# A change to a kernel

A Trainium2 kernel in raw Bass. Each change is traced through the code before it is run; then its result is given, and at the end why.

## The inputs

From the reference program:

~~~python
kernel_name = 'mk_xattn_ffn_d2_seqx_r8_c143a3'
~~~

The reference program's inputs, by name, type and shape:

~~~text
x: float32 [2, 256, 128]
ctx_1024: float32 [2, 512, 128]
mask_BxS2_bf1: bool [2, 512]
L0_xattn_Wq: float32 [128, 128]
L0_xattn_Wk: float32 [128, 128]
L0_xattn_Wv: float32 [128, 128]
L0_xattn_Wo: float32 [128, 128]
L0_xattn_bo: float32 [128]
L0_ffn_W_router: float32 [128, 8]
L0_ffn_b_router: float32 [8]
L0_ffn_W1: float32 [8, 128, 512]
L0_ffn_b1: float32 [8, 512]
L0_ffn_W2: float32 [8, 512, 128]
L0_ffn_b2: float32 [8, 128]
L1_xattn_cos: float32 [512, 32]
L1_xattn_sin: float32 [512, 32]
L1_xattn_ln_lat_g: float32 [128]
L1_xattn_ln_lat_b: float32 [128]
L1_xattn_ln_ctx_g: float32 [128]
L1_xattn_ln_ctx_b: float32 [128]
L1_xattn_Wq: float32 [128, 1024]
L1_xattn_Wkv: float32 [128, 2048]
L1_xattn_Wo: float32 [1024, 128]
L1_xattn_bo: float32 [128]
L1_ffn_weight: float32 [128, 128]
L1_ffn_bias: float32 [128]
~~~

## The kernel

This version passes the check below. Parts that the changes do not touch are left out, as marked.

~~~python
import math
from contextlib import ExitStack
import numpy as np
import concourse.bass as bass
from concourse import mybir
P = 128
B, S, S2, D = 2, 256, 512, 128
T, C = B * S, B * S2
TT, CT = T // P, C // P
QT, KT = S // P, S2 // P
H = 16
DK0 = D // H
DK1 = 64
HALF = DK1 // 2
PAIRS = H // 2
G = H // 4
E, FF, FT = 8, 4 * D, 4
NPART = 3
ROWS = NPART * NPART * DK0
MASK_ROW = ROWS
MAX_ROW = 96
NEG = 1.0e10
EPS = 1e-5
CLIP = 11.0
RING = 8
RING1 = 6
EARLY = 1
UNITS = B * H
ONE_ONE = float(np.uint32(0x3F803F80).view(np.float32))
MAGIC = 1.5 * 2.0 ** 23
def build(nc, a, out):
    f32, f32r, bf16, u8 = mybir.dt.float32, mybir.dt.float32r, mybir.dt.bfloat16, mybir.dt.uint8
    ALU, ACT, AX = mybir.AluOpType, mybir.ActivationFunctionType, mybir.AxisListType
    ctx = ExitStack()
    with ctx:
        def sb(name, shape, dt=f32):
            return ctx.enter_context(nc.sbuf_tensor(name, shape, dt))
        def over(name, shape, dt, offset):
            return nc.alloc_sbuf_tensor_at(name, shape, dt, offset=offset)
        def next_at():
            return (nc.sbuf_base + 31) // 32 * 32
        def sem(name):
            return ctx.enter_context(nc.semaphore(name))
        k_scr = nc.dram_tensor("k_scr", (B, NPART, P, S2), bf16, kind="Internal").ap()
        q_scr = nc.dram_tensor("q_scr", (B, NPART, P, S), bf16, kind="Internal").ap()
        m_scr = nc.dram_tensor("m_scr", (NPART, C), bf16, kind="Internal").ap()
        reg_k_at = next_at()
        reg_k = sb("reg_k", [P, 8192])
        Ks = reg_k[:, :].bitcast(bf16).rearrange("p (b h t) -> p b h t", b=B, h=H)
        kst0 = over("kst0", [P, H, S2], f32r, reg_k_at)
        reg_q = sb("reg_q", [P, 4096])
        Qs = reg_q[:, :].bitcast(bf16).rearrange("p (b h t) -> p b h t", b=B, h=H)
        rk1 = reg_q[:, :].rearrange("p (g h t) -> p g h t", g=G, h=2)
        wo1 = reg_q[:, 0:PAIRS * D].rearrange("p (a d) -> p a d", a=PAIRS)
        reg_p = sb("reg_p", [P, RING * 1024])
        prob = reg_p[:, :].rearrange("p (r n) -> p r n", r=RING)
        rot = reg_p[:, :].rearrange("p (r h w n) -> p r h w n", r=G, h=2, w=2)
        kround = reg_p[:, 6144:8192].rearrange("p (r n) -> p r n", r=4)
        qz = reg_p[:, 0:512].rearrange("p (t d) -> p t d", t=TT)
        qzb = reg_p[:, 512:768].bitcast(bf16).rearrange("p (t d) -> p t d", t=TT)
        qzT = reg_p[:, 768:1024].bitcast(bf16)
        reg_z = sb("reg_z", [P, 4096])
        kf = reg_z[:, 0:1024]
        qf = reg_z[:, 1024:1536]
        res = reg_z[:, 1536:2048]
# ... lines 66 to 78 left out
        wv1 = reg_p[:, 7168:8192]
        kst1 = [over(f"kst1_{i}", [P, H // 2, S2], f32r, at) for i, at in enumerate((w1_at, w2_at))]
        v1 = sb("v1", [P, CT, H * DK1])
        v0 = sb("v0", [P, CT, H, DK0 + 1])
        ctx_tok = sb("ctx_tok", [P, CT, D])
        wq1 = ctx_tok[:, :, :].rearrange("p c d -> p (c d)")
        ctxT = sb("ctxT", [P, C])
        x = sb("x", [P, TT, D])
        xb = sb("xb", [P, TT, D])
        y = sb("y", [P, TT, D])
        yT = sb("yT", [P, T])
        l0w = sb("l0w", [P, 4, D])
        wk1_at = next_at()
        wk1 = sb("wk1", [P, 2 * G, P])
        sums = ctxT[:, :].rearrange("p (r q) -> p r q", r=4)
        half_sums = v0[:, :, :, :].rearrange("p c h d -> p (c h d)")[:, 0:2 * S].rearrange("p (k q) -> p k q", k=2)
        reg_r_at = next_at()
        reg_r = sb("reg_r", [P, 2 * S2])
        cosT, sinT = reg_r[:, 0:S2], reg_r[:, S2:2 * S2]
        qq = [over(f"qq{i}", [P, 2, 2 * S], f32r, at) for i, at in enumerate((wk1_at, reg_r_at))]
        maskb = sb("maskb", [P, C], u8)
        mask16 = sb("mask16", [16, C // 16], u8)
# ... lines 101 to 115 left out
        scr1 = sb("scr1", [P, 1])
        st = sb("st", [P, CT + TT, 6])
        mv = sb("mv", [P, CT + TT, 2])
        ve = sb("ve", [P, CT + TT])
        rstd = sb("rstd", [P, CT + TT])
        shift = sb("shift", [P, CT])
        nmax = sb("nmax", [P, 2 * B, QT * H // 2])
        maxres = sb("maxres", [H, P])
# ... lines 124 to 127 left out
        wT = rs1[0:E, :, :].rearrange("p r q -> p (r q)")
        oT0 = yT
        gt = sb("gt", [P, QT, E, E])
        eq = sb("eq", [P, QT, E, E])
# ... lines 132 to 138 left out
        st2 = [ctx.enter_context(nc.psum_tensor(f"st{i}", [P, 1024], f32)) for i in range(2)]
        b4, b5, b6, b7 = (ctx.enter_context(nc.psum_tensor(f"b{i}", [P, 512], f32)) for i in (4, 5, 6, 7))
        bank = [st2[0][:, 0:512], st2[0][:, 512:1024], st2[1][:, 0:512], st2[1][:, 512:1024],
                b4[:, :], b5[:, :], b6[:, :], b7[:, :]]
        in_x, in_w0, in_ctxT, in_mask, in_ctx, in_cols, in_wv, in_rope, in_wk, in_small, in_w1, in_w2, \
            in_wq, in_wo, in_wf = (sem("in_" + n) for n in (
                "x", "w0", "ctxT", "mask", "ctx", "cols", "wv", "rope", "wk", "small", "w1", "w2", "wq", "wo", "wf"))
        consts = sem("consts")
        pool_step = sem("pool_step")
        stats = sem("stats")
        pow_done = sem("pow_done")
        dve_step = sem("dve_step")
        normed = sem("normed")
        tr = sem("tr")
        k0_ps, q0_ps, v0_ps = sem("k0_ps"), sem("q0_ps"), sem("v0_ps")
        q0_f, v0_sb = sem("q0_f"), sem("v0_sb")
        parts = sem("parts")
        mparts = sem("mparts")
        scr_k, scr_q = sem("scr_k"), sem("scr_q")
        scr_m = sem("scr_m")
        stack = [sem(f"stack{b}") for b in range(B)]
        ctx_shift, ctx_normed = sem("ctx_shift"), sem("ctx_normed")
        ctxn = sem("ctxn")
        v1_ps, v1_sb = sem("v1_ps"), sem("v1_sb")
        mx_ps, mx_done = sem("mx_ps"), sem("mx_done")
        misc_ps, misc_done = sem("misc_ps"), sem("misc_done")
        mt_parts = sem("mt_parts")
        max_rows = [sem(f"max_rows{q}") for q in range(2 * B)]
        st_ps, st_exp = sem("st_ps"), sem("st_exp")
        clipped, summed = sem("clipped"), sem("summed")
        pv0, o0_sb = sem("pv0"), sem("o0_sb")
        yT_sb = sem("yT_sb")
        rt_lg, rt_ex, rt_w, x_b2 = sem("rt_lg"), sem("rt_ex"), sem("rt_w"), sem("x_b2")
        h_ps, h_sb, y_ps, y_acc = sem("h_ps"), sem("h_sb"), sem("y_ps"), sem("y_acc")
        rot_m, rkey_sb = sem("rot_m"), sem("rkey_sb")
        kh_sb, kl_sb = sem("kh_sb"), sem("kl_sb")
        kst_out = [[sem(f"kst{b}_out{i}") for i in range(2)] for b in range(B)]
        xbias, x_new = sem("xbias"), sem("x_new")
        q1_ps, qh_sb, ql_sb = sem("q1_ps"), sem("qh_sb"), sem("ql_sb")
        pv1, o1_sb = sem("pv1"), sem("o1_sb")
        sc_ps, sc_sb = sem("sc_ps"), sem("sc_sb")
        qz_sb, qz_ps, qzT_sb, f_ps, fin = (sem(n) for n in ("qz_sb", "qz_ps", "qzT_sb", "f_ps", "fin"))
        stored = sem("stored")
        block = ctx.enter_context(nc.Block())
        order = []
        maxima = [("mx", q, i) for q in range(2 * B) for i in range(H)]
        def next_maxima(n):
            for _ in range(min(n, len(maxima))):
                order.append(maxima.pop(0))
                if order[-1][2] == 1 and order[-1][1]:
                    order.append(("mt", order[-1][1] - 1))
            if order[-1][0] == "st" and ("mt", 2 * B - 1) not in order:
                order.append(("mt", 2 * B - 1))
        for n in range(EARLY, 2 * CT):
            next_maxima(2)
            order.append(("v1", n))
        tail = [[("t1", b * QT), ("t1", b * QT + 1), ("t2", b), ("wo", b), ("yt", b), ("rt", b), ("wt", b), ("b2", b)]
                for b in range(B)]
        left = list(tail[0])
        for u in range(UNITS):
            order.append(("st", u))
            next_maxima(1)
            if u > 4 and u % 4:
                order.append(("pv", u // 4 - 1, u % 4 - 1))
            next_maxima(1)
            if u > 4 and u % 4 == 3:
                order.append(("pv", u // 4 - 1, 3))
            if u >= H + 3 and left:
                order.append(left.pop(0))
        order += [("pv", 2 * G - 1, k) for k in range(KT)]
        order += left
        order.append(("hid", 0))
        left = list(tail[1])
        kp_at = {1: 0, 3: 1, 5: 2, 7: 3, 9: 4, 10: 5, 12: 6, 13: 7}
        for n in range(B * E):
            if n + 1 < B * E:
                order.append(("hid", n + 1))
            if n in kp_at:
                order.append(("kp", kp_at[n]))
            order.append(("yy", n))
            if kp_at.get(n - 1, G) < G:
                order.append(("ks", kp_at[n - 1]))
            if n < E:
                order.append(left.pop(0))
            if E - 1 <= n < E + 2:
                order.append(("ln1", 0, n - E + 1))
            if n == E + 2:
                order.append(("l1t", 0))
            if n >= B * E - 2:
                order.append(("q1", n - B * E + 2))
        for n in range(UNITS // 2):
            for e in range(2):
                order.append(("s1", 2 * n + e))
                if n == 0 and e == 0:
                    order.append(("ln1", 1, 0))
# ... lines 234 to 253 left out
        def key_parts(i):
            if i < G:
                return rot[:, i, :, 1, :], rot[:, i, :, 0, :]
            i -= G
            return kround[:, 2 * (i % 2):2 * (i % 2) + 2, :], rk1[:, i // 2 * 2:i // 2 * 2 + 2, i % 2, :]
        def stacked(b, h):
            return kst0[:, h, :] if b == 0 else kst1[h // (H // 2)][:, h % (H // 2), :]
        def stacked_half(b, g, j, part, half):
            r = part * DK1 + half * HALF
            if b == 0:
                return kst0[r:r + HALF, 4 * g + j:4 * g + j + 5:4, :].bitcast(f32)
            return kst1[g // 2][r:r + HALF, j:j + 5:4, :].bitcast(f32)
        @block.sync
        def _(sp):
            def load(dst, src, s):
                sp.dma_start(dst, src).then_inc(s, 16)
            load(x[:, :, :], a["x"].rearrange("t p d -> p t d"), in_x)
            load(ctxT[:, :], a["ctxT"], in_ctxT)
            load(l0w[:, :, :], a["l0w"].rearrange("n p d -> p n d"), in_w0)
            load(mask16[:, :], a["mask"].rearrange("a (p n) -> (a p) n", p=16), in_mask)
            load(maskb[:, :], a["mask"].broadcast_to([P, C]), in_mask)
            load(ctx_tok[:, :, :], a["ctx"].rearrange("t p d -> p t d"), in_ctx)
            load(wv1, a["wv1"], in_wv)
            for dst, name in ((bias0, "bias0"), (bias1, "bias1"), (bias2, "bias2"), (brow, "brow")):
# ... lines 278 to 282 left out
            for b in range(B):
                kp = kparts if b == 0 else kparts1
                qp = qparts if b == 0 else qparts1
                def stack_keys(i):
                    r = i * NPART * DK0
                    sp.dma_start(Ks[r:r + NPART * DK0, b, :, :],
                                 k_scr[b].rearrange("j (d h) t -> (j d) h t", h=H)).then_inc(stack[b], 16)
                def stack_queries(i):
                    for j in range(NPART):
                        r = (i * NPART + j) * DK0
                        sp.dma_start(Qs[r:r + DK0, b, :, :],
                                     q_scr[b, i].rearrange("(d h) t -> d h t", h=H)).then_inc(stack[b], 16)
# ... lines 295 to 314 left out
                sp.dma_start(Ks[MASK_ROW:MASK_ROW + NPART, b, :, :],
                             m_scr[:, None, b * S2:(b + 1) * S2].broadcast_to([NPART, H, S2])).then_inc(stack[b], 16)
            for q in range(4):
                load(cosT[32 * q:32 * q + 32, :], a["cosT"], in_rope)
# ... lines 319 to 346 left out
                    for j in range(4):
                        sp.dma_start(stacked_half(1, i // 2 * 2, j, part, i % 2),
                                     key_parts(G + i)[part][HALF * j:HALF * (j + 1), :, :]).then_inc(kst_out[1][i % 2], 16)
            for i in range(2):
                sp.wait_ge(kst_out[1][i], 16 * 8)
            sp.dma_start(wo1, a["wo1"].rearrange("(a p) d -> p a d", p=P)).then_inc(in_wo, 16)
            sp.wait_ge(fin, 1)
            sp.dma_start(out.rearrange("t p d -> p t d"), qz[:, :, :]).then_inc(stored, 16)
            sp.wait_ge(stored, 16)
        @block.gpsimd
        def _(pool):
            steps = [0]
            def link(ins):
                steps[0] += 1
                ins.then_inc(pool_step, 1)
                pool.wait_ge(pool_step, steps[0])
            nc.gpsimd.memset(mhalf[:, :], -0.5)
            nc.gpsimd.memset(ones[:, :], 1.0)
            nc.gpsimd.memset(onesb[:, :], 1.0)
            nc.gpsimd.memset(tri[:, :, :], 1.0)
            link(nc.gpsimd.memset(ident[:, :], 0.0))
            link(nc.gpsimd.affine_select(out=ident[:, :], in_=ident[:, :], compare_op=ALU.not_equal, fill=1.0,
                                         base=0, pattern=[[-1, P]], channel_multiplier=1))
            link(nc.gpsimd.tensor_copy(identb[:, :], ident[:, :]))
            nc.gpsimd.affine_select(out=tri[:, :, :], in_=tri[:, :, :], compare_op=ALU.is_ge, fill=0.0,
                                    base=-1, pattern=[[1, E], [-1, E]], channel_multiplier=0).then_inc(consts, 1)
            pool.wait_ge(consts, 1)
            powers = [0]
            def power(tiles, first=CT):
                powers[0] += 1
                pool.wait_ge(stats, powers[0])
                nc.gpsimd.tensor_tensor(rstd[:, first:first + tiles], ve[:, first:first + tiles],
                                        mhalf[:, :].broadcast_to([P, tiles]), ALU.pow).then_inc(pow_done, 1)
            link(nc.gpsimd.memset(reg_q[64:128, 0:2048], ONE_ONE))
            power(TT)
            pool.wait_ge(pow_done, 1)
            nc.gpsimd.memset(reg_k[64:128, 0:4096], 0.0).then_inc(consts, 1)
            pool.wait_ge(consts, 2)
            pool.wait_ge(in_mask, 32)
            link(nc.gpsimd.tensor_scalar(mval[:, 0, :], mask16[:, :], NEG, NEG, ALU.mult, ALU.subtract))
            link(nc.gpsimd.tensor_copy(mpart[:, 0, :], mval[:, 0, :]))
            link(nc.gpsimd.tensor_tensor(mval[:, 1, :], mval[:, 0, :], mpart[:, 0, :], ALU.subtract))
            link(nc.gpsimd.tensor_copy(mpart[:, 1, :], mval[:, 1, :]))
            nc.gpsimd.tensor_tensor(mpart[:, 2, :], mval[:, 1, :], mpart[:, 1, :], ALU.subtract).then_inc(mparts, 1)
            pool.wait_ge(mparts, 1)
            power(CT, 0)
            pool.wait_ge(pow_done, 2)
            link(nc.gpsimd.memset(v0[:, :, :, DK0:DK0 + 1], 1.0))
            link(nc.gpsimd.memset(reg_q[64:128, 2048:4096], ONE_ONE))
            nc.gpsimd.memset(reg_k[64:128, 4096:8192], 0.0).then_inc(consts, 1)
            pool.wait_ge(consts, 3)
            pool.wait_ge(in_small, 16 * 8)
            nc.gpsimd.tensor_tensor(xb[:, :, :], x[:, :, :], bias0[:, None, :].broadcast_to([P, TT, D]),
                                    ALU.add).then_inc(xbias, 1)
            for item in order:
                kind = item[0]
                if kind == "wo":
                    power(QT)
                elif kind == "ln1":
                    _, b, i = item
                    if i < 2:
                        power(QT)
                    if i != 1:
                        continue
                    pool.wait_ge(x_new, B + b + 1)
                    nc.gpsimd.tensor_tensor(xb[:, b * QT:(b + 1) * QT, :], x[:, b * QT:(b + 1) * QT, :],
                                            bias1[:, None, :].broadcast_to([P, QT, D]), ALU.add).then_inc(xbias, 1)
                elif kind == "kp":
                    n = item[1]
                    pool.wait_ge(rot_m, n + 1)
                    for half, op in ((0, ALU.subtract), (1, ALU.add)):
                        src = rot[:, n % G, half, :, :]
                        dst = src[:, 0, :] if n < G else rk1[:, n - G, half, :]
                        nc.gpsimd.tensor_tensor(dst, src[:, 0, :], src[:, 1, :], op).then_inc(rkey_sb, 1)
                elif kind == "s1":
                    u = item[1]
                    pool.wait_ge(clipped, u + 1)
                    if u:
                        pool.wait_ge(summed, u)
                    p4 = prob[:, u % RING1, :].rearrange("p (k q) -> p k q", k=KT)
                    link(nc.gpsimd.tensor_tensor(half_sums, p4[:, 0:2, :], p4[:, 2:4, :], ALU.add))
                    if u >= 4:
                        pool.wait_ge(pv1, (u - 4) // 2 + 1)
                    nc.gpsimd.tensor_tensor(sums[:, u % 4, :], half_sums[:, 0, :], half_sums[:, 1, :],
                                            ALU.add).then_inc(summed, 1)
                elif kind == "w1o":
                    b = item[1]
                    power(QT)
                    pool.wait_ge(x_new, 2 * B + b + 1)
                    nc.gpsimd.tensor_tensor(xb[:, b * QT:(b + 1) * QT, :], x[:, b * QT:(b + 1) * QT, :],
                                            bias2[:, None, :].broadcast_to([P, QT, D]), ALU.add).then_inc(xbias, 1)
        @block.scalar
        def _(act):
            def load(dst, src, s):
                act.dma_start(dst, src).then_inc(s, 16)
            load(lncol[:, :], a["lncol"], in_cols)
            def values(n):
                act.wait_ge(v1_ps, n + 1)
                nc.scalar.activation(v1[:, n // 2, 512 * (n % 2):512 * (n % 2) + 512], bank[n % 4],
                                     ACT.Copy).then_inc(v1_sb, 1)
            act.wait_ge(q0_ps, 1)
            nc.scalar.activation(qf, bank[6], ACT.Copy, scale=1.0 / math.sqrt(DK0)).then_inc(q0_f, 1)
            for i in range(2):
                act.wait_ge(v0_ps, i + 1)
                nc.scalar.activation(v0[:, 4 * i:4 * i + 4, :, 0:DK0],
                                     bank[2 + i].rearrange("p (c h d) -> p c h d", c=4, h=H),
                                     ACT.Copy).then_inc(v0_sb, 1)
            act.wait_ge(ctx_shift, 1)
            for c in range(CT):
                last = nc.scalar.activation(ctx_tok[:, c, :], ctx_tok[:, c, :], ACT.Identity, scale=rstd[:, c:c + 1],
                                            bias=shift[:, c:c + 1])
            last.then_inc(ctx_normed, 1)
            act.wait_ge(in_cols, 16)
            for i in range(2):
                act.wait_ge(tr, 2 + i)
                nc.scalar.activation(ctxT[:, 512 * i:512 * i + 512], bank[i], ACT.Identity,
                                     scale=lncol[:, 2:3], bias=lncol[:, 3:4]).then_inc(ctxn, 1)
            for n in range(EARLY):
                values(n)
            for item in order:
# ... lines 467 to 488 left out
                elif kind == "l1t":
                    b = item[1]
                    act.wait_ge(misc_ps, misc[item])
                    nc.scalar.activation(yT[:, b * S:(b + 1) * S], bank[7][:, 0:S], ACT.Identity,
                                         scale=lncol[:, 0:1], bias=lncol[:, 1:2]).then_inc(misc_done, 1)
                elif kind == "ks":
# ... lines 495 to 514 left out
                    nc.scalar.activation(prob[:, u % RING1, :], st2[u % 2][:, :], ACT.Exp,
                                         scale=DK1 ** -0.5).then_inc(st_exp, 1)
        @block.vector
        def _(dve):
            steps = [0]
            def link(ins):
                steps[0] += 1
                ins.then_inc(dve_step, 1)
                dve.wait_ge(dve_step, steps[0])
            norms = [0]
            def norm_stats(src, first, tiles, at=CT):
                for t in range(tiles):
                    last = nc.vector.bn_stats(st[:, at + t, :], src[:, first + t, :])
                link(last)
                for t in range(tiles):
                    last = nc.vector.bn_aggr(mv[:, at + t, :], st[:, at + t, :])
                link(last)
                nc.vector.tensor_scalar_add(ve[:, at:at + tiles], mv[:, at:at + tiles, 1], EPS).then_inc(stats, 1)
                norms[0] += 1
            def norm_apply(dst, src, first, tiles):
                dve.wait_ge(pow_done, norms[0])
                for t in range(tiles):
                    last = nc.vector.tensor_scalar(dst[:, first + t, :], src[:, first + t, :], mv[:, CT + t, 0:1],
                                                   rstd[:, CT + t:CT + t + 1], ALU.subtract, ALU.mult)
                last.then_inc(normed, 1)
            def layer_norm(dst, src, first, tiles):
                norm_stats(src, first, tiles)
                norm_apply(dst, src, first, tiles)
            def split(dst, src, tmp):
                link(nc.vector.tensor_copy(dst[0], src))
                link(nc.vector.tensor_tensor(tmp, src, dst[0], ALU.subtract))
                link(nc.vector.tensor_copy(dst[1], tmp))
                return nc.vector.tensor_tensor(dst[2], tmp, dst[1], ALU.subtract)
            def take(item):
                dve.wait_ge(misc_ps, misc[item])
            dve.wait_ge(in_x, 16)
            norm_stats(x, 0, TT)
            norm_apply(y, x, 0, TT)
            dve.wait_ge(in_mask, 32)
            for b in range(B):
                kp = kparts if b == 0 else kparts1
                qp = qparts if b == 0 else qparts1
                dve.wait_ge(k0_ps, b + 1)
                link(nc.vector.tensor_tensor(kf[:, b * S2:(b + 1) * S2], bank[4 + b],
                                             maskb[:, b * S2:(b + 1) * S2], ALU.mult))
                if b == 0:
                    dve.wait_ge(tr, 1)
                    nc.vector.tensor_copy(yT[:, :], bank[7]).then_inc(yT_sb, 1)
                split([kp[:, j, :] for j in range(NPART)], kf[:, b * S2:(b + 1) * S2], res).then_inc(parts, 1)
                if b == 0:
                    dve.wait_ge(q0_f, 1)
                dve.wait_ge(parts, 2 * b + 1)
                split([qp[:, j, :] for j in range(NPART)], qf[:, b * S:(b + 1) * S], res2).then_inc(parts, 1)
                dve.wait_ge(parts, 2 * b + 2)
                if b == 0:
                    dve.wait_ge(in_ctx, 16)
                    norm_stats(ctx_tok, 0, CT, at=0)
                    dve.wait_ge(pow_done, 2)
                    nc.vector.scalar_tensor_tensor(out=shift[:, :], in0=mv[:, 0:CT, 0], scalar=-1.0, in1=rstd[:, 0:CT],
                                                   op0=ALU.mult, op1=ALU.mult).then_inc(ctx_shift, 1)
            nc.vector.memset(bank[6], 0.0).then_inc(o0_sb, 1)
            mx = 0
            for item in order:
                kind = item[0]
                if kind == "mx":
                    _, q, i = item
                    mx += 1
                    dve.wait_ge(mx_ps, mx)
                    nc.vector.tensor_reduce(nmax[:, q, i:i + 1], bank[4 + mx % 2], AX.X, ALU.max,
                                            negate=True).then_inc(mx_done, 1)
                elif kind == "mt":
                    q = item[1]
                    take(item)
                    src = bank[7][0:H, 0:P]
                    dst = maxpart[:, q, :, :]
                    link(nc.vector.tensor_copy(dst[:, 0, :], src))
                    nc.vector.tensor_tensor(maxres[:, :], src, dst[:, 0, :], ALU.subtract).then_inc(misc_done, 1)
                    dve.wait_ge(misc_done, misc[item])
                    link(nc.vector.tensor_copy(dst[:, 1, :], maxres[:, :]))
                    nc.vector.tensor_tensor(dst[:, 2, :], maxres[:, :], dst[:, 1, :], ALU.subtract).then_inc(mt_parts, 1)
                elif kind == "pv" and item[2] == KT - 1:
                    g = item[1]
                    dve.wait_ge(pv0, g + 1)
                    if g == 0:
                        dve.wait_ge(stack[1], 16 * 14)
                    nc.vector.tensor_copy(o0[:, g, :], bank[6][:, 0:S]).then_inc(o0_sb, 1)
                elif kind == "t1":
                    t = item[1]
                    take(item)
                    o = bank[7].rearrange("p (h c) -> p h c", h=H)
                    link(nc.vector.reciprocal(rs0[:, t, :], o[:, :, DK0]))
                    nc.vector.tensor_tensor(on0[:, t, :, :], o[:, :, 0:DK0],
                                            rs0[:, t, :, None].broadcast_to([P, H, DK0]), ALU.mult).then_inc(misc_done, 1)
                elif kind == "t2":
                    b = item[1]
                    take(item)
                    nc.vector.tensor_copy(oT0[:, b * S:(b + 1) * S], bank[7][:, 0:S]).then_inc(misc_done, 1)
                elif kind in ("wo", "w1o"):
# ... lines 613 to 633 left out
                elif kind == "yt":
                    b = item[1]
                    take(item)
                    nc.vector.tensor_copy(yT[:, b * S:(b + 1) * S], bank[7][:, 0:S]).then_inc(misc_done, 1)
                elif kind == "rt":
                    b = item[1]
# ... lines 640 to 653 left out
                    link(nc.vector.tensor_tensor(eq[:, :, :, :], eq[:, :, :, :],
                                                 tri[:, None, :, :].broadcast_to([P, QT, E, E]), ALU.mult))
                    link(nc.vector.tensor_tensor(gt[:, :, :, :], gt[:, :, :, :], eq[:, :, :, :], ALU.add))
                    link(nc.vector.tensor_reduce(rank[:, r, :], gt[:, :, :, :], AX.X, ALU.add))
                    dve.wait_ge(rt_ex, b + 1)
                    link(nc.vector.scalar_tensor_tensor(out=wgt[:, r, :], in0=rank[:, r, :], scalar=2.0, in1=ex[:, r, :],
                                                        op0=ALU.is_lt, op1=ALU.mult))
                    link(nc.vector.tensor_reduce(top[:, r], wgt[:, r, :], AX.X, ALU.add))
                    link(nc.vector.reciprocal(top[:, r], top[:, r]))
                    nc.vector.tensor_tensor(wgt[:, r, :], wgt[:, r, :], top[:, r, None].broadcast_to([P, QT, E]),
                                            ALU.mult).then_inc(rt_w, 1)
                elif kind == "wt":
                    b = item[1]
# ... lines 667 to 674 left out
                elif kind == "yy":
# ... lines 676 to 680 left out
                    for t in range(QT):
                        last = nc.vector.scalar_tensor_tensor(
                            out=x[:, b * QT + t, :], in0=bank[4 + n % 2][:, t * D:(t + 1) * D],
                            scalar=wgt[:, b * QT + t, e:e + 1], in1=x[:, b * QT + t, :], op0=ALU.mult, op1=ALU.add)
                    last.then_inc(y_acc, 1)
                    if e == E - 1:
                        dve.wait_ge(y_acc, n + 1)
                        nc.vector.tensor_copy(scr1[:, 0:1], x[:, b * QT, 0:1]).then_inc(x_new, 1)
                elif kind == "kp":
# ... lines 690 to 695 left out
                    take(item)
                    nc.vector.tensor_tensor(r[:, 0, 1, :], bank[7], sinT, ALU.mult)
                    nc.vector.tensor_tensor(r[:, 1, 0, :], bank[7], cosT, ALU.mult).then_inc(misc_done, 1)
                    nc.vector.tensor_tensor(r[:, 0, 0, :], bank[6], cosT, ALU.mult)
                    nc.vector.tensor_tensor(r[:, 1, 1, :], bank[6], sinT, ALU.mult).then_inc(rot_m, 1)
                elif kind == "ks":
                    i = item[1]
# ... lines 703 to 710 left out
                elif kind == "ln1":
# ... lines 712 to 716 left out
                    if i < 2:
                        norm_stats(y if i else x, b * QT, QT)
                elif kind == "s1":
                    u = item[1]
# ... lines 721 to 723 left out
                elif kind == "o1":
# ... lines 725 to 727 left out
                    nc.vector.tensor_tensor(oT1[:, n // PAIRS, n % PAIRS, :],
                                            bank[4 + n % 2][:, 0:S], rs1[:, n % 2, :], ALU.mult).then_inc(o1_sb, 1)
                    if n == 3:
                        nc.vector.tensor_reduce(sc[:, 1:2], wf[:, :], AX.X, ALU.add,
                                                apply_absolute_value=True).then_inc(sc_sb, 1)
            nc.vector.tensor_scalar_mul(sc[:, 4:5], sc[:, 2:3], 0.5)
            link(nc.vector.tensor_scalar_mul(sc[:, 5:6], sc[:, 2:3], -0.5))
            link(nc.vector.tensor_scalar(qw[:, 1, :], wf[:, :], sc[:, 5:6], None, ALU.is_lt))
            link(nc.vector.scalar_tensor_tensor(out=qw[:, 0, :], in0=wf[:, :], scalar=sc[:, 4:5], in1=qw[:, 1, :],
                                                op0=ALU.is_gt, op1=ALU.subtract))
            dve.wait_ge(sc_ps, 1)
            link(nc.vector.tensor_reduce(sc[:, 1:2], bank[7][:, 0:2 * P], AX.X, ALU.max))
            link(nc.vector.tensor_scalar_mul(sc[:, 5:6], sc[:, 1:2], 1.0 / 127.0))
            link(nc.vector.reciprocal(sc[:, 6:7], sc[:, 5:6]))
            link(nc.vector.tensor_scalar(qz[:, :, :], y[:, :, :], sc[:, 6:7], MAGIC, ALU.mult, ALU.add))
            nc.vector.tensor_scalar(qzb[:, :, :], qz[:, :, :], MAGIC, -128.0, ALU.subtract, ALU.max).then_inc(qz_sb, 1)
            link(nc.vector.tensor_tensor(sc[:, 7:8], sc[:, 5:6], sc[:, 2:3], ALU.mult))
            dve.wait_ge(qz_ps, 1)
            nc.vector.tensor_scalar(qzT[:, :], bank[4].bitcast(bf16)[:, 0:T], 127.0, None, ALU.min).then_inc(qzT_sb, 1)
            dve.wait_ge(xbias, 1 + 2 * B)
            dve.wait_ge(f_ps, 1)
            nc.vector.scalar_tensor_tensor(out=qz[:, :, :], in0=bank[6].rearrange("p (t d) -> p t d", t=TT),
                                           scalar=sc[:, 7:8], in1=xb[:, :, :], op0=ALU.mult, op1=ALU.add).then_inc(fin, 1)
        @block.tensor
        def _(pe):
            def mm(o, l, r, start=True, stop=True):
                return nc.tensor.matmul(o, l, r, start=start, stop=stop)
            def transposes(src, first, tiles, dst):
                for t in range(tiles):
                    last = nc.tensor.transpose(dst[:, t * P:(t + 1) * P], src[:, first + t, :], ident[:, :])
                return last
            def values(n):
                if n >= 4:
                    pe.wait_ge(v1_sb, n - 3)
                mm(bank[n % 4], ctxT[:, (n // 2) * P:(n // 2 + 1) * P],
                   wv1[:, 512 * (n % 2):512 * (n % 2) + 512]).then_inc(v1_ps, 1)
            def free(item):
                if misc[item] > 1:
                    pe.wait_ge(misc_done, misc[item] - 1)
            pe.wait_ge(in_w0, 16)
            pe.wait_ge(in_ctxT, 16)
            for b in range(B):
                mm(bank[4 + b], l0w[:, 1, :], ctxT[:, b * S2:(b + 1) * S2]).then_inc(k0_ps, 1)
            pe.wait_ge(consts, 1)
            pe.wait_ge(normed, 1)
            transposes(y, 0, TT, bank[7]).then_inc(tr, 1)
            for i in range(2):
                for c in range(4):
                    ct = 4 * i + c
                    last = mm(bank[2 + i][:, c * D:(c + 1) * D], ctxT[:, ct * P:(ct + 1) * P], l0w[:, 2, :])
                last.then_inc(v0_ps, 1)
                if i == 0:
                    pe.wait_ge(yT_sb, 1)
                    mm(bank[6], l0w[:, 0, :], yT[:, :]).then_inc(q0_ps, 1)
            pe.wait_ge(ctx_normed, 1)
            for i in range(2):
                transposes(ctx_tok, 4 * i, 4, bank[i]).then_inc(tr, 1)
            pe.wait_ge(in_wv, 16)
            pe.wait_ge(v0_sb, 2)
            pe.wait_ge(ctxn, 2)
            for n in range(EARLY):
                values(n)
            mx = 0
            for item in order:
                kind = item[0]
                if item in misc:
                    free(item)
                if kind == "v1":
                    values(item[1])
                elif kind == "mx":
                    _, q, i = item
                    b, h, t = q // 2, 8 * (q % 2) + i // 2, i % 2
                    if q % 2 == 0 and i == 0:
                        if b == 0:
                            pe.wait_ge(parts, 3)
                        pe.wait_ge(stack[b], 16 * 14)
                    mx += 1
                    if mx > 2:
                        pe.wait_ge(mx_done, mx - 2)
                    mm(bank[4 + mx % 2], Qs[0:MAX_ROW, b, h, t * P:(t + 1) * P], Ks[0:MAX_ROW, b, h, :]).then_inc(mx_ps, 1)
                elif kind == "mt":
                    q = item[1]
                    pe.wait_ge(mx_done, (q + 1) * H)
                    nc.tensor.transpose(bank[7][0:H, 0:P], nmax[:, q, :],
                                        ident[:, :]).then_inc(misc_ps, 1)
                elif kind == "st":
                    u = item[1]
                    b, h = u // H, u % H
                    if u % 8 == 0:
                        pe.wait_ge(max_rows[u // 8], 16 * NPART)
                    if u == 0:
                        pe.wait_ge(v1_sb, 2 * CT)
                    if u >= 2:
                        pe.wait_ge(st_exp, u - 1)
                    for k in range(KT):
                        last = mm(st2[u % 2][:, k * S:(k + 1) * S], Ks[:, b, h, k * P:(k + 1) * P], Qs[:, b, h, :])
                    last.then_inc(st_ps, 1)
                elif kind == "pv":
# ... lines 826 to 830 left out
                    for j in range(4):
                        u = 4 * g + j
                        last = mm(bank[6][32 * j:32 * j + DK0 + 1, 0:S], v0[:, b * KT + k, u % H, :],
                                  prob[:, u % RING, k * S:(k + 1) * S], start=(k == 0), stop=(k == KT - 1))
                    if k == KT - 1:
# ... lines 836 to 850 left out
                elif kind == "wo":
                    b = item[1]
                    for t in range(QT):
                        last = mm(bank[7][:, t * D:(t + 1) * D], oT0[:, (b * QT + t) * P:(b * QT + t + 1) * P], l0w[:, 3, :])
                    last.then_inc(misc_ps, 1)
                elif kind in ("yt", "l1t"):
# ... lines 857 to 859 left out
                elif kind == "rt":
                    b = item[1]
                    pe.wait_ge(in_small, 16 * 8)
                    for t in range(QT):
                        last = mm(bank[7][:, t * E:(t + 1) * E], yT[:, (b * QT + t) * P:(b * QT + t + 1) * P], wr[:, :])
                    last.then_inc(misc_ps, 1)
                elif kind == "wt":
# ... lines 867 to 871 left out
                elif kind == "b2":
                    b = item[1]
                    for t in range(QT):
                        last = mm(bank[7][:, t * D:(t + 1) * D], wT[:, (b * QT + t) * P:(b * QT + t + 1) * P], b2[:, :])
                    last.then_inc(misc_ps, 1)
                elif kind == "hid":
# ... lines 878 to 884 left out
                    for f in range(FT):
                        if n >= 1:
                            pe.wait_ge(h_sb, (n - 1) * FT + f + 1)
                        mm(bank[f][:, 0:S], w1[:, e, f * P:(f + 1) * P], yT[:, b * S:(b + 1) * S]).then_inc(h_ps, 1)
                elif kind == "yy":
                    n = item[1]
# ... lines 891 to 897 left out
                    for t in range(QT):
                        for f in range(FT):
                            last = mm(bank[4 + n % 2][:, t * D:(t + 1) * D], hT[:, n % 2, f, t * P:(t + 1) * P],
                                      w2[:, e, f, :], start=(f == 0), stop=(f == FT - 1))
                    last.then_inc(y_ps, 1)
                elif kind == "kp":
# ... lines 904 to 910 left out
                    for part in range(2):
                        last = mm(bank[6 + part], wk1[:, 2 * g + part, :], ctxT[:, b * S2:(b + 1) * S2])
                    last.then_inc(misc_ps, 1)
                elif kind == "q1":
# ... lines 915 to 923 left out
                    for e in range(2):
                        for twice in range(2):
                            w = (2 * p + e) * DK1
                            last = mm(bank[6][twice * DK1:(twice + 1) * DK1, e * S:(e + 1) * S], wq1[:, w:w + DK1],
                                      yT[:, b * S:(b + 1) * S])
                    last.then_inc(q1_ps, 1)
                elif kind == "s1":
# ... lines 931 to 941 left out
                    for k in range(KT):
                        for part in range(2):
                            last = mm(st2[u % 2][:, k * S:(k + 1) * S], stacked(b, h)[:, k * P:(k + 1) * P],
                                      qq[u // 2 % 2][:, part, (h % 2) * S:(h % 2 + 1) * S], start=(part == 0), stop=(part == 1))
                    last.then_inc(st_ps, 1)
                elif kind == "o1":
# ... lines 948 to 955 left out
                    for k in range(KT):
                        for e in range(2):
                            h = 2 * p + e
                            mm(dst[64 * e:64 * e + 64, 0:S], v1[:, b * KT + k, h * DK1:(h + 1) * DK1],
                               prob[:, (2 * n + e) % RING1, k * S:(k + 1) * S], start=(k == 0), stop=(k == KT - 1))
                    pe.wait_ge(summed, 2 * n + 2)
                    for e in range(2):
                        last = mm(dst[64 * e:64 * e + 64, S:2 * S], ones[:, 0:64], sums[:, (2 * n + e) % 4, :])
                    last.then_inc(pv1, 1)
                elif kind == "w1p":
# ... lines 966 to 968 left out
                    for t in range(QT):
                        for p in range(item[1], item[2]):
                            mm(bank[7 - t][:, 0:D], oT1[:, 1, p, t * P:(t + 1) * P], wo1[:, p, :],
                               start=(p == 0), stop=False)
                elif kind == "w1o":
                    b = item[1]
                    if b == 0:
                        pe.wait_ge(in_wo, 16)
                        pe.wait_ge(sc_sb, 1)
                        mm(bank[7][:, S:S + 1], ones[:, :], sc[:, 1:2])
                    pe.wait_ge(o1_sb, PAIRS * (b + 1))
                    for t in range(QT):
                        if b == 1:
                            p = PAIRS - 1
                            last = mm(bank[7 - t][:, 0:D], oT1[:, b, p, t * P:(t + 1) * P], wo1[:, p, :], start=False)
                            continue
                        for p in range(PAIRS):
                            last = mm(bank[7][:, t * D:(t + 1) * D], oT1[:, b, p, t * P:(t + 1) * P], wo1[:, p, :],
                                      start=(p == 0), stop=(p == PAIRS - 1))
                    last.then_inc(misc_ps, 1)
            pe.wait_ge(misc_done, len(misc))
            for b in range(B):
                pe.wait_ge(sc_sb, 2 + b)
                last = mm(bank[7][:, b * P:(b + 1) * P], sc[:, 3 * b:3 * b + 1].broadcast_to([P, P]), ident[:, :])
            last.then_inc(sc_ps, 1)
            pe.wait_ge(qz_sb, 1)
# ... lines 995 to 998 left out
            for t in range(TT):
                last = mm(bank[6][:, t * D:(t + 1) * D], qzT[:, t * P:(t + 1) * P], qw[:, 0, :])
            last.then_inc(f_ps, 1)
def kernel(**inputs):
# ... lines 1003 to 1008 left out
    arrays = {
        "x": v["x"].reshape(TT, P, D),
        "ctx": v["ctx_1024"].reshape(CT, P, D),
        "ctxT": v["ctx_1024"].reshape(C, D).T,
        "mask": v["mask_BxS2_bf1"].reshape(1, C).view(np.uint8),
        "l0w": np.stack([v["L0_xattn_Wq"].T[:, dh], v["L0_xattn_Wk"].T[:, dh], v["L0_xattn_Wv"].T, v["L0_xattn_Wo"].T]),
        "bias0": v["L0_xattn_bo"].reshape(1, D),
        "bias1": v["L1_xattn_bo"].reshape(1, D),
# ... lines 1017 to 1026 left out
    aps = {n: nc.dram_tensor("in_" + n, a.shape, mybir.dt.from_np(a.dtype), kind="ExternalInput").ap()
           for n, a in arrays.items()}
    out = nc.dram_tensor("out_0", (TT, P, D), mybir.dt.float32, kind="ExternalOutput").ap()
# ... lines 1030 to 1033 left out
~~~

## The check

Each version is built for the chip and then run in the instruction-level simulator with its race detector on. The run must end, and the outputs must be finite and agree with the reference within bounds. A version can fail by a data race, a semaphore race, a deadlock, NaN or inf, wrong values, a read of memory that it has not written, or a refusal by the build. The simulator fills memory that was never written with NaN and refuses most reads of bytes that still belong to an earlier tile. The race detector takes semaphore waits and drains, with what follows from them, as order. Queue order serves between TensorE's matmuls and transposes, except in the row-tile case below; on another engine it does not order a compute instruction's write after an earlier compute instruction's read, whatever the distance. It also counts as data races, when nothing orders them, two engines on one PSUM bank and 32-partition quadrant, reads included; two matmuls from different row tiles of one tiling mode into one bank and quadrant; and two Pool instructions in which different Q7 cores both read or both write the same 16 partitions, the cores being counted from each operand's start partition. A wait on an engine's compute instruction covers its earlier compute instructions. Most reads of SBUF or PSUM bytes last written under another tensor's name are refused, padding included.

## Change 1, to the kernel above

~~~diff
--- before.py
+++ after.py
@@ -24,7 +24,7 @@
 CLIP = 11.0
 RING = 8
 RING1 = 6
-EARLY = 1
+EARLY = 8
 UNITS = B * H
 ONE_ONE = float(np.uint32(0x3F803F80).view(np.float32))
 MAGIC = 1.5 * 2.0 ** 23
@@ -192,6 +192,7 @@
         for n in range(EARLY, 2 * CT):
             next_maxima(2)
             order.append(("v1", n))
+        next_maxima(3 * H // 2 - 2 * (2 * CT - EARLY))
         tail = [[("t1", b * QT), ("t1", b * QT + 1), ("t2", b), ("wo", b), ("yt", b), ("rt", b), ("wt", b), ("b2", b)]
                 for b in range(B)]
         left = list(tail[0])
@@ -382,6 +383,8 @@
             pool.wait_ge(pow_done, 1)
             nc.gpsimd.memset(reg_k[64:128, 0:4096], 0.0).then_inc(consts, 1)
             pool.wait_ge(consts, 2)
+            power(CT, 0)
+            pool.wait_ge(pow_done, 2)
             pool.wait_ge(in_mask, 32)
             link(nc.gpsimd.tensor_scalar(mval[:, 0, :], mask16[:, :], NEG, NEG, ALU.mult, ALU.subtract))
             link(nc.gpsimd.tensor_copy(mpart[:, 0, :], mval[:, 0, :]))
@@ -389,8 +392,6 @@
             link(nc.gpsimd.tensor_copy(mpart[:, 1, :], mval[:, 1, :]))
             nc.gpsimd.tensor_tensor(mpart[:, 2, :], mval[:, 1, :], mpart[:, 1, :], ALU.subtract).then_inc(mparts, 1)
             pool.wait_ge(mparts, 1)
-            power(CT, 0)
-            pool.wait_ge(pow_done, 2)
             link(nc.gpsimd.memset(v0[:, :, :, DK0:DK0 + 1], 1.0))
             link(nc.gpsimd.memset(reg_q[64:128, 2048:4096], ONE_ONE))
             nc.gpsimd.memset(reg_k[64:128, 4096:8192], 0.0).then_inc(consts, 1)
@@ -550,6 +551,8 @@
             dve.wait_ge(in_x, 16)
             norm_stats(x, 0, TT)
             norm_apply(y, x, 0, TT)
+            dve.wait_ge(in_ctx, 16)
+            norm_stats(ctx_tok, 0, CT, at=0)
             dve.wait_ge(in_mask, 32)
             for b in range(B):
                 kp = kparts if b == 0 else kparts1
@@ -562,16 +565,13 @@
                     nc.vector.tensor_copy(yT[:, :], bank[7]).then_inc(yT_sb, 1)
                 split([kp[:, j, :] for j in range(NPART)], kf[:, b * S2:(b + 1) * S2], res).then_inc(parts, 1)
                 if b == 0:
+                    dve.wait_ge(pow_done, 2)
+                    nc.vector.scalar_tensor_tensor(out=shift[:, :], in0=mv[:, 0:CT, 0], scalar=-1.0, in1=rstd[:, 0:CT],
+                                                   op0=ALU.mult, op1=ALU.mult).then_inc(ctx_shift, 1)
                     dve.wait_ge(q0_f, 1)
                 dve.wait_ge(parts, 2 * b + 1)
                 split([qp[:, j, :] for j in range(NPART)], qf[:, b * S:(b + 1) * S], res2).then_inc(parts, 1)
                 dve.wait_ge(parts, 2 * b + 2)
-                if b == 0:
-                    dve.wait_ge(in_ctx, 16)
-                    norm_stats(ctx_tok, 0, CT, at=0)
-                    dve.wait_ge(pow_done, 2)
-                    nc.vector.scalar_tensor_tensor(out=shift[:, :], in0=mv[:, 0:CT, 0], scalar=-1.0, in1=rstd[:, 0:CT],
-                                                   op0=ALU.mult, op1=ALU.mult).then_inc(ctx_shift, 1)
             nc.vector.memset(bank[6], 0.0).then_inc(o0_sb, 1)
             mx = 0
             for item in order:
@@ -766,19 +766,18 @@
                     pe.wait_ge(misc_done, misc[item] - 1)
             pe.wait_ge(in_w0, 16)
             pe.wait_ge(in_ctxT, 16)
-            for b in range(B):
-                mm(bank[4 + b], l0w[:, 1, :], ctxT[:, b * S2:(b + 1) * S2]).then_inc(k0_ps, 1)
+            mm(bank[4], l0w[:, 1, :], ctxT[:, 0:S2]).then_inc(k0_ps, 1)
             pe.wait_ge(consts, 1)
             pe.wait_ge(normed, 1)
             transposes(y, 0, TT, bank[7]).then_inc(tr, 1)
+            mm(bank[5], l0w[:, 1, :], ctxT[:, S2:2 * S2]).then_inc(k0_ps, 1)
+            pe.wait_ge(yT_sb, 1)
+            mm(bank[6], l0w[:, 0, :], yT[:, :]).then_inc(q0_ps, 1)
             for i in range(2):
                 for c in range(4):
                     ct = 4 * i + c
                     last = mm(bank[2 + i][:, c * D:(c + 1) * D], ctxT[:, ct * P:(ct + 1) * P], l0w[:, 2, :])
                 last.then_inc(v0_ps, 1)
-                if i == 0:
-                    pe.wait_ge(yT_sb, 1)
-                    mm(bank[6], l0w[:, 0, :], yT[:, :]).then_inc(q0_ps, 1)
             pe.wait_ge(ctx_normed, 1)
             for i in range(2):
                 transposes(ctx_tok, 4 * i, 4, bank[i]).then_inc(tr, 1)
~~~

### Trace

1. The diff, hunk by hunk.
 - EARLY goes from 1 to 8: `values(0..7)` run before the order loop on PE and ACT (banks 0-3, `v1`, `v1_ps`, `v1_sb`).
 - `next_maxima(3 * H // 2 - 2 * (2 * CT - EARLY))` is added: bank 4/5, `nmax`, `mx_ps`, `mx_done`, and the places of `mt` (bank 7, `misc`).
 - Pool: `power(CT, 0)` and its wait move ahead of the mask arithmetic (`ve`, `rstd`, `stats`, `pow_done`, `mparts`).
 - DVE: `norm_stats(ctx_tok, 0, CT, at=0)` moves ahead of the `in_mask` wait; `shift` moves between the key and query splits.
 - PE: the second key matmul (bank 5) goes behind the y transposes, and the q0 matmul (bank 6) ahead of the v0 groups (banks 2, 3).

2. Count of early values. With 2*CT = 16, `values(n)` runs for n = 0..7 up front and 8..15 from the order. PE n=0..3 use banks 0..3 after `ctxn` 2 and `v0_sb` 2, so the ACT reads of banks 0/1 and 2/3 are over. n=4 waits `v1_sb` 1, n=7 waits 4, n=8 waits 5, n=15 waits 12. The shown ACT prologue produces 8 increments in the same order. Operands: `ctxT` after `ctxn` 2, `wv1` after `in_wv` 16. The bank reuse closes.

3. Could the new count of maxima starve `st`? The loop adds 8*2 = 16, the new call 24-16 = 8, total 24 before st 0; formerly 30. `mt 0` is appended with the 18th maximum (q=1, i=1), so it precedes st 0. `mt 1` comes with the 34th: 24+2(u+1) = 34 gives u=4, before st 8. `mt 2` comes with the 50th, u=12, before st 16. The 64th is at u=19. At u=20 the first `next_maxima(1)` finds the list empty and `order[-1][0] == "st"`, so `mt 3` is appended, before st 24. All four `max_rows` waits have an earlier producer in the order.

4. Does `mt` still find its maxima? PE waits `mx_done` (q+1)*16: 16, 32, 48, 64. At those points 18, 34, 50 and 64 are emitted. The two-deep ring, `if mx > 2: pe.wait_ge(mx_done, mx - 2)`, is unaffected. The first maximum uses bank 5, whose `kf` read by DVE precedes `parts` 3; PE waits for that. Bank 4 was read earlier still on DVE.

5. `mt 3` now falls behind `("t1", 0)`, popped at u=19, and before `("t1", 1)`. Can bank 7 be overwritten under the DVE? `free(item)` makes PE wait `misc_done` for misc[item]-1, and the DVE `t1` increments it after its last bank-7 read. The inner `dve.wait_ge(misc_done, misc[item])` of `mt 3` is met by its own increment, with the preceding item already done. The numbering of `misc` is left out (partly left out: kernel), but the printed uses treat it as one serial count in order. No cycle arises: `t1 0` follows pv(3,3) on both engines, and `mt 3` depends on neither st 24 nor later work.

6. The first maximum of batch 1 is the 33rd and carries `pe.wait_ge(stack[1], 16 * 14)`. It moves from after st 1 to after st 4. Do st 0..4 need batch 1? They read `Qs`/`Ks` with b=0 only, and `v0`. DVE's first `o0` copy has its own `dve.wait_ge(stack[1], 16 * 14)`. Exps 2..4 into `prob` could now precede the batch-1 stacking; whether `kparts1` or `qparts1` share those bytes is left out (partly left out: kernel). Likewise `v1` chunks 0..3 are now written before `stack[0]` is awaited; the declaration `v1 = sb("v1", ...)` is its own allocation and no printed view overlays it.

7. Pool move. `power(CT, 0)` waits `stats` 2. Increment 1 is from `norm_stats(x...)`, increment 2 from the moved `norm_stats(ctx_tok...)`, both on DVE in order. Pool awaits `pow_done` 1, `consts` 2, then `pow_done` 2, so each instruction next to the move is separated from its neighbour. The memset of `reg_k[64:128]` uses cores counted from partition 64, yet `pool.wait_ge(consts, 2)` stands before the power. `mval` steps follow the wait on `pow_done` 2, and the `v0` memset follows `mparts` 1. Step counts inside `link` are unchanged.

8. Can the Pool move deadlock? DVE needs only `in_ctx` for statistics after `norm_apply`, and that load is issued by sync among its printed initial loads. DVE's `pow_done` 2 wait then depends on Pool work that waits only `stats` 2 and `consts` 2. `mparts` comes later but has no hold over it. No ring.

9. DVE data. Context statistics write `st`, `mv`, `ve` columns 0..7; x uses 8..11. `norms[0]` becomes 2 only after `norm_apply` waited `pow_done` 1, and it was 2 before the next layer norm in the old version too. `shift` reads `mv` after a linked `bn_aggr`, and `rstd[:, 0:CT]` after `pow_done` 2. ACT's in-place `ctx_tok` write waits `ctx_shift`, behind the linked `bn_stats` reads. `dve.wait_ge(parts, 1)` still stands before the query split, so the key split is finished before `qp` work. `in_mask` is still awaited before `maskb` is read.

10. PE reorder. DVE waits `k0_ps` 1, links its bank 4 product, waits `tr` 1, copies bank 7, increments `yT_sb`. PE reaches `yT_sb` after k0(0), transposes and k0(1), none of which waits for DVE beyond `normed`. q0 then feeds ACT, `q0_f` feeds DVE. Meanwhile PE writes banks 5, 6, 2, 3, while DVE reads 4 and 7, no shared bank, and ACT reads 6 after `q0_ps`. DVE takes bank 5 only at `k0_ps` 2. The `memset(bank[6])` comes after DVE's `q0_f` wait.

11. `ctxT` is overwritten by ACT after `tr` 2 and 3. Are all raw readers done? k0, k0 second half and both v0 groups precede those transposes on PE. The Trainium skill's TensorE page states that matmuls start and complete in program order, so `tr` 2 implies their reads ended.

12. `wv1` sits at columns 7168..8191, ring slot 7. Exp 7 follows st 0, which waits `v1_sb` 16, so all value matmuls are complete before the overwrite.

13. Weighing. Semaphore totals match, no printed wait lost its producer, and order stays consistent across engines. The riskiest new access is `values(0..7)` into banks 0-3 straight after the prologue, closed by `pe.wait_ge(v0_sb, 2)`, `pe.wait_ge(ctxn, 2)` and `pe.wait_ge(v1_sb, n - 3)`. The remaining doubt is overlays in left-out lines touched by the later `stack[1]` wait. The forecast is that the version passes.

Verdict before the run: it passes the check (chance of passing: 80 in 100).

### Result

The version passed the check.

## Why change 1 passed

A near version deadlocked:

~~~text
DeadlockException: Deadlock detected!
simulate(): machine quiescent with 37 timeline(s) still parked — deadlock:
  core 0 I-1138: parked on SemWait { wait: SyncWait { sync_type: semaphore, id: 139, ant_name: Some("mx_ps"), wait_mode: sem_ge_imm, wait_value: Some(17), wait_reg: None }, receive_overhead_ns: 7 }
  core 0 I-127: parked on SemWait { wait: SyncWait { sync_type: semaphore, id: 143, ant_name: Some("mt_parts"), wait_mode: sem_ge_imm, wait_value: Some(1), wait_reg: None }, receive_overhead_ns: 0 }
[cut]
~~~

From that version to this one:

~~~diff
--- before.py
+++ after.py
@@ -193,4 +193,5 @@
             next_maxima(2)
             order.append(("v1", n))
+        next_maxima(3 * H // 2 - 2 * (2 * CT - EARLY))
         tail = [[("t1", b * QT), ("t1", b * QT + 1), ("t2", b), ("wo", b), ("yt", b), ("rt", b), ("wt", b), ("b2", b)]
                 for b in range(B)]
~~~

The easiest place to break was the position of the first `mt` item. PE stops at `st` 0 on `pe.wait_ge(max_rows[u // 8], 16 * NPART)`. The printed names suggest that those rows come from `mt` 0; the lines between are left out. `next_maxima` appends `mt` 0 only with the maximum q=1, i=1, which is the 18th.

With `EARLY = 8` the value loop has 8 trips and gives 16 maxima. The old value of 1 gave 15 trips and 30 maxima, which put `mt` 0 ahead of `st` 0. The added `next_maxima(3 * H // 2 - 2 * (2 * CT - EARLY))` asks for 24 - 16 = 8 more, so 24 maxima and `mt` 0 precede `st` 0.

The near version lacks that line. There PE has issued 16 maxima and stands at `st` 0, with the 17th and 18th and `mt` 0 behind it. The message fits: one instruction is parked on `mx_ps` 17, likely the DVE reduction's wait, and another on `mt_parts` 1, likely the wait of the queue that moves the maximum rows. The deciding rule comes from the code: the PE, ACT, DVE and Pool blocks each walk `order` in sequence, so a wait cannot be met by work behind it on the same queue. The message confirms it.

On a chip. No chip run of this version is shown, and a pass in the simulator leaves that open.

The trace in hindsight. Step 3 decided it: 24 maxima come before `st` 0, and `mt` 0 comes with the 18th. Its later counts recount correctly: 34 at u=4, 50 at u=12, 64 at u=19, `mt` 3 at u=20.

Step 6 is false where it says of `st` 0..4 "They read `Qs`/`Ks` with b=0 only, and `v0`": those matmuls read only `Ks` and `Qs`; `v0` is read by `pv`. Step 8 is false in "waits only `stats` 2 and `consts` 2": Pool also passes `consts` 1, `stats` 1 and `pow_done` 1 first. Neither changes the outcome.

Steps 5 and 6 rested partly on left-out lines (`misc`, `kparts1`, `qparts1`). The pass settles both doubts for the checker only.

To carry over. When a change shortens a loop that also emits interleaved producer items into a shared order, recount how many items precede the first consumer, and check that the item which triggers the producer of its awaited semaphore, here the 18th maximum, still comes before it.
